# A change to a kernel

A Trainium2 kernel in raw Bass. Each change is traced through the code before it is run; then its result is given, and at the end why.

## The inputs

The reference program's inputs, by name, type and shape:

~~~text
x: float32 [2, 512, 128]
ctx_1024: float32 [2, 154, 128]
fside_Bx16xSxS2_0: float32 [2, 16, 512, 154]
fside_BxSxS2_0: float32 [2, 512, 154]
mask_BxS2_bk0: bool [2, 154]
mask_BxS2_ik0: int32 [2, 154]
g_xattn: float32 [4]
g_ffn: float32 [4]
L0_xattn_Wq: float32 [128, 1024]
L0_xattn_Wk: float32 [128, 1024]
L0_xattn_Wv: float32 [128, 1024]
L0_xattn_Wo: float32 [1024, 128]
L0_xattn_bo: float32 [128]
L0_ffn_router_w: float32 [32, 128]
L0_ffn_expert_weights: float32 [32, 128, 128]
L1_xattn_Wq: float32 [128, 128]
L1_xattn_bq: float32 [128]
L1_xattn_Wk: float32 [128, 128]
L1_xattn_bk: float32 [128]
L1_xattn_Wv: float32 [128, 128]
L1_xattn_bv: float32 [128]
L1_xattn_Wo: float32 [128, 128]
L1_xattn_bo: float32 [128]
L1_ffn_U1: float32 [128, 32]
L1_ffn_V1: float32 [32, 512]
L1_ffn_b1: float32 [512]
L1_ffn_U2: float32 [512, 32]
L1_ffn_V2: float32 [32, 128]
L1_ffn_b2: float32 [128]
L2_xattn_Wq: float32 [128, 128]
L2_xattn_bq: float32 [128]
L2_xattn_Wk: float32 [128, 128]
L2_xattn_bk: float32 [128]
L2_xattn_Wv: float32 [128, 128]
L2_xattn_bv: float32 [128]
L2_xattn_beta_risk: float32 []
L2_xattn_beta_prio: float32 []
L2_xattn_beta_impl: float32 []
L2_ffn_weight: float32 [128, 128]
L2_ffn_bias: float32 [128]
L3_xattn_q_w: float32 [128, 128]
L3_xattn_q_b: float32 [128]
L3_xattn_k_w: float32 [128, 128]
L3_xattn_k_b: float32 [128]
L3_xattn_v_w: float32 [128, 128]
L3_xattn_v_b: float32 [128]
L3_ffn_gate_w: float32 [16, 128]
L3_ffn_expert_bias: float32 [16]
L3_ffn_w1: float32 [16, 64, 128]
L3_ffn_b1: float32 [16, 64]
L3_ffn_w2: float32 [16, 128, 64]
L3_ffn_b2: float32 [16, 128]
L3_ffn_w3: float32 [16, 64, 128]
L3_ffn_b3: float32 [16, 64]
L3_ffn_sw1: float32 [128, 128]
L3_ffn_sb1: float32 [128]
L3_ffn_sw2: float32 [128, 128]
L3_ffn_sb2: float32 [128]
L3_ffn_sw3: float32 [128, 128]
L3_ffn_sb3: float32 [128]
~~~

## The kernel

This version passes the check below. Parts that the changes do not touch are left out, as marked.

~~~python
from contextlib import ExitStack
import concourse.bass as bass
from concourse import mybir
F32 = mybir.dt.float32
BF16 = mybir.dt.bfloat16
I32 = mybir.dt.int32
U32 = mybir.dt.uint32
U16 = mybir.dt.uint16
U8 = mybir.dt.uint8
ALU = mybir.AluOpType
ACT = mybir.ActivationFunctionType
AX = mybir.AxisListType
B, S, D, SK = 2, 512, 128, 154
KM, KR = 128, SK - 128
RR = 4 * KR
KP = 160
TILES = S // 128
HALVES = 16
HT = S
BR = 3
NP = 5
E0, E3 = 32, 16
F3N = 1 + E3 // 2
NB = 3
NEG = -1.0e30
KINDS = ["attn", "moe0", "attn", "lowrank", "attn2", "fp8", "attn", "moe3"]
UNITS = {0: 8, 2: 16, 6: 16}
LAGS = {0: (3, 5, 6, 8), 2: (3, 5, 8, 10), 6: (3, 5, 8, 10)}
PARTS = [(0, 0), (0, 1), (1, 0), (1, 1), (0, 2), (2, 0), (1, 2)]
CR = 16 * len(PARTS) + 1
def kind(q):
    return KINDS[q // 2]
def layer(q):
    return q // 4
# ... lines 35 to 67 left out
def unit(s, k):
    return 2 * s + k // UNITS[s], k % UNITS[s]
def tail_end(s):
    return UNITS[s] + LAGS[s][3]
def second_tail(s):
    return 21 if s == 0 else 2 * UNITS[s] + 2
def head_steps(q):
    k0 = q % 2 * UNITS[q // 2]
    return steps(q // 2, k0, k0 + 2)
def rest_steps(q, part):
    s, n = q // 2, UNITS[q // 2]
    if q % 2 == 0:
        cuts = (2, 4, 6, n) if s == 0 else (2, 5, 8, n)
    else:
        first = tail_end(s)
        cuts = (first, first + 2, first + 4, second_tail(s))
    return steps(s, cuts[part], cuts[part + 1])
def tail_steps(q):
    s, n = q // 2, UNITS[q // 2]
    return steps(s, n + 2, tail_end(s)) if q % 2 == 0 else steps(s, second_tail(s), n + tail_end(s))
def rest_units(part):
    return (range(2, 5), range(5, 8), range(8, 16))[part]
def walk(head, tail, stats, turn, project, rest):
    for part in (stats, turn, project):
        part(0)
    for q in range(HALVES):
        head(q)
        if q > 0:
            tail(q - 1)
        for i, part in enumerate((stats, turn, project)):
            if q + 1 < HALVES:
                part(q + 1)
            rest(q, i)
    tail(HALVES - 1)
PREP = [("k", 1), ("v", 1, 0), ("v", 1, 1), ("k", 3), ("v", 3, 0), ("v", 3, 1), ("k", 2), ("v", 2, 0), ("v", 2, 1)]
def moe3_units(part):
    return (range(1, 3), range(3, 5), range(5, F3N - 1))[part]
# ... lines 105 to 110 left out
    def of_steps(events):
        for what, q, n in events:
            if what == "transpose":
                keys.append(("t", q, n))
            if what == "turn sums":
                keys.append(("rt", q, n))
            if what == "expand":
                keys.append(("rx", q, n))
            if what == "finish":
                keys.append(("fin", q, n))
    def head(q):
        if kind(q) == "attn":
            of_steps(head_steps(q))
    def tail(q):
        if kind(q) == "attn":
            of_steps(tail_steps(q))
        elif kind(q) != "moe0":
            keys.append(("fin", q))
    def turn(q):
        keys.append(("ln", q))
    def project(q):
        if kind(q) in ("attn", "attn2") and q >= 2:
            keys.append(("q", q))
        elif kind(q) in ("moe0", "moe3"):
            keys.append(("logits", q))
        elif kind(q) == "lowrank":
            keys.append(("p1", q))
# ... lines 138 to 154 left out
def s_uses():
    keys = []
    for q in range(HALVES):
        n = {"attn": UNITS.get(q // 2), "moe0": 16, "lowrank": 2, "attn2": 1, "fp8": 0, "moe3": F3N}[kind(q)]
        keys += [(q, i) for i in range(n)]
    return keys
def build(nc, t, out):
    T_USE = {key: (i % 2, i // 2) for i, key in enumerate(t_uses())}
    S_USE = {key: (i % 2, i // 2) for i, key in enumerate(s_uses())}
    P_KEYS = [(q, n) for q in range(HALVES) for n in range(UNITS[q // 2] if kind(q) == "attn" else
                                                           1 if kind(q) == "attn2" else 0)]
    P_USE = {key: i for i, key in enumerate(P_KEYS)}
    M_USE = {key: i for i, key in enumerate((q, tt) for q in range(HALVES) if kind(q) == "attn" for tt in range(TILES))}
    O_KEYS = [(q, p) for q in range(HALVES) if kind(q) == "attn" for p in range(2)] + [(q, 0) for q in (14, 15)]
    O_USE = {key: i for i, key in enumerate(O_KEYS)}
    PAIR_USE = {key: i for i, key in enumerate((q, p) for q in (4, 5, 12, 13) for p in range(2))}
    P_READY = {8: 17, 9: 18}
    BIAS_USE = {key: i for i, key in enumerate((q, n) for q in (4, 5) for n in range(16))}
    with ExitStack() as ctx:
        def sb(name, shape, dt=F32):
            return ctx.enter_context(nc.sbuf_tensor(name, shape, dt))
        def ps(name, cols):
            return ctx.enter_context(nc.psum_tensor(name, [128, cols], F32))
        def sem(name):
            return ctx.enter_context(nc.semaphore(name))
# ... lines 180 to 191 left out
        rows = sb("rows", [1, 4 * 128])
# ... lines 193 to 229 left out
        ks = {1: sb("ks1", [128, 8, 2, B * SK], BF16),
              3: keyed[:, 2560:2560 + 2464].bitcast(BF16).rearrange("p (a h k) -> p a h k", a=8, h=2)}
# ... lines 232 to 235 left out
        tg_bias = sb("tg_bias", [128, D])
# ... lines 237 to 239 left out
        xnT = [sb(f"xnT{b}", [128, HT]) for b in range(B)]
        qT = sb("qT", [128, HT])
        parts = sb("parts", [128, 3, HT], BF16)
        left = sb("left", [128, HT])
# ... lines 244 to 262 left out
        qs = [early[:, 2 * i:2 * i + 2].rearrange("p i h c -> p (i h c)").bitcast(BF16).rearrange(
            "p (a c) -> p a c", a=8) for i in range(2)]
# ... lines 265 to 280 left out
        fq = work[:, 5120:6144].rearrange("p (n c) -> p n c", n=2)
# ... lines 282 to 285 left out
        x8 = work[:, 2048:2560].bitcast(BF16).rearrange("p (b c) -> p b c", b=B)
        am = sb("am", [128, 2])
        am2 = sb("am2", [2, 4])
        fsc = sb("fsc", [128, 8])
# ... lines 290 to 295 left out
        LOADS = ["const", "ctxT", "x", "wk0", "wv0", "wq0T", "wo0", "cols", "wide", "rows", "routerT", "w_exp0",
# ... lines 297 to 310 left out
        xn_ready = sem("xn_ready")
        xnT_ready = sem("xnT_ready")
        max_ready = sem("max_ready")
        bias_exp_done = sem("bias_exp_done")
        rsum_ready = sem("rsum_ready")
        probs_ready = sem("probs_ready")
        split = sem("split")
        q_stacked = [sem(f"q_stacked{i}") for i in range(4)]
        k_stacked = {i: sem(f"k_stacked{i}") for i in (1, 3)}
        ones_set = sem("ones_set")
        parts_saved = sem("parts_saved")
        sums_ready = sem("sums_ready")
        rexp_ready = sem("rexp_ready")
        exp_in = sem("exp_in")
        exp_out = sem("exp_out")
        gate_ready = sem("gate_ready")
        acc_first = sem("acc_first")
        mult_ready = sem("mult_ready")
        acc_added = sem("acc_added")
        acc_read = sem("acc_read")
# ... lines 331 to 335 left out
        quant_ready = sem("quant_ready")
        x_final = sem("x_final")
        stored = sem("stored")
        def t_bank(key):
            return psT[T_USE[key][0]]
        def wait_t_free(eng, key):
            i, n = T_USE[key]
            if n > 0:
                eng.wait_ge(t_free[i], n)
        def wait_t_full(eng, key):
            i, n = T_USE[key]
            eng.wait_ge(t_full[i], n + 1)
        def wait_t_read(eng, key):
            i, n = T_USE[key]
            eng.wait_ge(t_free[i], n + 1)
        def slot(q, n):
            return slot_view[:, S_USE[q, n][0]]
        def wait_s_free(eng, q, n):
            i, k = S_USE[q, n]
            if k > 0:
                eng.wait_ge(s_free[i], k)
        def wait_s_full(eng, q, n):
            i, k = S_USE[q, n]
            eng.wait_ge(s_full[i], k + 1)
        def wait_s_read(eng, q, n):
            i, k = S_USE[q, n]
            eng.wait_ge(s_free[i], k + 1)
        def wait_exp_done(eng, q, n):
            if layer(q) == 1:
                eng.wait_ge(bias_exp_done, BIAS_USE[q, n] + 1)
            elif kind(q) == "attn2":
                eng.wait_ge(exp_out, EXP_OUT[q])
            else:
                wait_s_read(eng, q, n)
        EXP_IN = {2: 1, 3: 2, 14: 3, 15: 4}
        EXP_OUT = {2: 1, 3: 2, 8: 3, 9: 4, 14: 5, 15: 6}
        STACKS = {("k", 1): 0, ("k", 3): 1, 4: 2, 5: 3, 12: 4, 13: 5}
        Q_STACK = {4: 0, 5: 1, 12: 2, 13: 3}
        LAST_STACK = {("k", 3): ("k", 1), 4: ("k", 3), 5: 4, 12: 5, 13: 12}
        def wait_stacked(eng, key):
            if key in Q_STACK:
                eng.wait_ge(q_stacked[Q_STACK[key]], 16 * len(PARTS))
            else:
                eng.wait_ge(k_stacked[key[1]], 16 * (2 * len(PARTS) + 1))
        X_SCALE = {0: 0, 1: 4, 2: 1, 3: 5, 4: 2, 5: 6, 6: 3, 7: 7}
        def turned_by(q, n):
            if layer(q) == 3:
                return "scalar" if n % 4 == 0 else "vector"
            if layer(q) == 1:
                return "vector" if n % 4 == 3 else "scalar"
            return "scalar" if n % 2 == 0 else "vector"
        def rem_turned_by(q):
            return "vector" if layer(q) == 3 else "scalar"
        def tile_of(q, n):
            return n // (UNITS[q // 2] // TILES), n % (UNITS[q // 2] // TILES)
# ... lines 391 to 411 left out
        def _(sp):
            def load(name, dst, src):
                sp.dma_start(dst, src).then_inc(loaded[name], 16)
            load("const", const[:, :], t["const"])
            load("ctxT", ctxT[:, :, :], t["ctxT"])
# ... lines 417 to 423 left out
            def load_bias(i):
                b, tt = i // TILES, i % TILES
                src = t["fside4"][b, :, 128 * tt:128 * tt + 128, :].rearrange("h p k -> p h k")
                sp.dma_start(bias1[:, i % BR, :, :], src).then_inc(bias_loaded[i], 16)
            for i in range(BR):
                load_bias(i)
            load("phi", phi[:, :, :], t["phi"].rearrange("(t p) k -> p t k", p=128))
            for name, dst in (("u1", u1), ("v1", v1), ("u2", u2), ("v2b", v2b), ("gate3T", gate3T),
                              ("b2_exp", b2_exp)):
                load(name, dst[:], t[name])
            def save_parts(key, n):
                sp.wait_ge(split, STACKS[key] + 1)
                if STACKS[key] > 0:
                    wait_stacked(sp, LAST_STACK[key])
                sp.dma_start(t["parts"][:, :, 0:n], parts[:, :, 0:n]).then_inc(parts_saved, 16)
                sp.wait_ge(parts_saved, 16 * (STACKS[key] + 1))
            def stack_keys(i):
                save_parts(("k", i), B * SK)
                src = t["parts"][:, :, 0:B * SK].rearrange("(a h d) n k -> h d a n k", h=2, d=8)
                for c, (_, part) in enumerate(PARTS):
                    for h in range(2):
                        r0 = 16 * c + 8 * h
                        sp.dma_start(ks[i][r0:r0 + 8, :, h, :], src[h, :, :, part, :]).then_inc(k_stacked[i], 16)
                sp.dma_start(ks[i][CR - 1:CR, :, :, :].rearrange("p a h k -> p (a h) k"),
                             mask_b[i][0:1, :].unsqueeze(1).broadcast_to([1, 16, B * SK])).then_inc(k_stacked[i], 16)
            def stack_queries(q):
                save_parts(q, HT)
                if q == 4:
                    sp.wait_ge(ones_set, 2)
                if q >= 12:
                    wait_s_full(sp, q - 8, UNITS[6] - 1)
                src = t["parts"][:, :, :].rearrange("(a r) n c -> r a n c", r=16)
                for c, (part, _) in enumerate(PARTS):
                    sp.dma_start(qs[q % 2][16 * c:16 * c + 16, :, :], src[:, :, part, :]).then_inc(
                        q_stacked[Q_STACK[q]], 16)
            sp.wait_ge(consts_ready, 1)
            stack_keys(1)
            stack_keys(3)
            stack_queries(4)
            wait_s_full(sp, 3, 15)
            for name, dst in (("w1T", w1T), ("w3T", w3T), ("w2T", w2T)):
                load(name, dst, t[name])
            for i in range(BR, 8):
                if i == BR + 2:
                    stack_queries(5)
                old = i - BR
                wait_s_read(sp, 4 + old // TILES, 4 * (old % TILES) + 3)
                load_bias(i)
            sp.wait_ge(am_ready, 1)
            load("pair_sel", pair_sel.bitcast(U16), t["pair_sel"])
            stack_queries(12)
            stack_queries(13)
            for b in range(B):
                sp.wait_ge(x_final, b + 1)
                sp.dma_start(out[b].rearrange("(t p) d -> p t d", p=128),
                             x[:, TILES * b:TILES * b + TILES, :]).then_inc(stored, 16)
            sp.wait_ge(stored, 32)
        @block.tensor
        def _(pe):
            mm = nc.tensor.matmul
            def begin_t(key):
                wait_t_free(pe, key)
                return t_bank(key)
            def end_t(ins, key):
                ins.then_inc(t_full[T_USE[key][0]], 1)
# ... lines 489 to 599 left out
            def turn_sums(q, p):
                key = ("rt", q, p)
                bank = begin_t(key)
                pe.wait_ge(sums_ready, PAIR_USE[q, p] + 1)
                for c in range(2):
                    last = nc.tensor.transpose(bank[0:16, 128 * c:128 * c + 128],
                                               pair_rsums[:, O_USE[q, p] % 2, c, :], ident)
                end_t(last, key)
            def expand(q, p):
                wait_t_read(pe, ("rt", q, p))
                key = ("rx", q, p)
                bank = begin_t(key)
                end_t(mm(bank[:, 0:256], head_sel, rT[:, :], start=True, stop=True), key)
# ... lines 613 to 644 left out
            def tokens_major(key, lhs_of, rhs):
                bank = begin_t(key)
                w = rhs.shape[1]
                for tt in range(TILES):
                    last = mm(bank[:, w * tt:w * tt + w], lhs_of(tt), rhs, start=True, stop=True)
                end_t(last, key)
            def expert_unit(q, n):
                tt, part = n // 4, n % 4
                wait_s_free(pe, q, n)
                sl = slot(q, n)
                for g in range(2):
                    e = 8 * part + 4 * g
                    last = mm(sl[:, 2 * g:2 * g + 2, :].rearrange("p g c -> p (g c)"),
                              xnT[q % 2][:, 128 * tt:128 * tt + 128],
                              w_exp0[:, e:e + 4, :].rearrange("p e d -> p (e d)"), start=True, stop=True)
                last.then_inc(s_full[S_USE[q, n][0]], 1)
            def lowrank_unit(q, n):
                wait_s_free(pe, q, n)
                sl = slot(q, n)
                for g in range(2):
                    c = 2 * n + g
                    last = mm(sl[:, 2 * g:2 * g + 2, :].rearrange("p g c -> p (g c)"), v1[:, 128 * c:128 * c + 128],
                              p1, start=True, stop=True)
                last.then_inc(s_full[S_USE[q, n][0]], 1)
            def moe3_unit(q, n):
                wait_s_free(pe, q, n)
                sl = slot(q, n)
                for g, w in enumerate((w1T, w3T)):
                    last = mm(sl[:, 2 * g:2 * g + 2, :].rearrange("p g c -> p (g c)"), w[:, n, :], xnT[q % 2][:, :],
                              start=True, stop=True)
                last.then_inc(s_full[S_USE[q, n][0]], 1)
            def gate_spread(q, n):
                key = ("gb", q, n)
                bank = begin_t(key)
                end_t(mm(bank[:, :], pair_sel[:, n - 1, :], gT_b, start=True, stop=True), key)
            def moe3_out(q, n):
                if n == 0:
                    wait_s_read(pe, q, 0)
                    pe.wait_ge(o_free, O_USE[q, 0])
                else:
                    wait_t_read(pe, ("gb", q, n))
                src = h3[:, 0, :] if n == 0 else hg[:, n % 2, :]
                last = mm(psO[:, :], w2T[:, n, :], src, start=n == 0, stop=n == F3N - 1)
                last.then_inc(o_full if n == F3N - 1 else y_done, 1)
            def project(q):
                b, k = q % 2, kind(q)
                pe.wait_ge(xnT_ready, q + 1)
                if k in ("attn", "attn2") and q >= 2:
                    key = ("q", q)
                    bank = begin_t(key)
                    w = {1: wq1, 2: wq2, 3: wq3}[layer(q)]
                    end_t(mm(bank[:, :], w, xnT[b][:, :], start=True, stop=True), key)
                elif k in ("moe0", "moe3"):
                    if q == 2:
                        pe.wait_ge(loaded["routerT"], 16)
                    if q == 14:
                        pe.wait_ge(loaded["gate3T"], 16)
                    tokens_major(("logits", q), lambda tt: xnT[b][:, 128 * tt:128 * tt + 128],
                                 (routerT if k == "moe0" else gate3T)[:, :])
                elif k == "lowrank":
                    if q == 6:
                        for n in ("u1", "v1", "u2", "v2b"):
                            pe.wait_ge(loaded[n], 16)
                    key = ("p1", q)
                    bank = begin_t(key)
                    end_t(mm(bank[0:32, :], u1[:, :], xnT[b][:, :], start=True, stop=True), key)
# ... lines 711 to 736 left out
            def turn(q):
                key = ("ln", q)
                bank = begin_t(key)
                pe.wait_ge(xn_ready, q + 1)
                for tt in range(TILES):
                    last = nc.tensor.transpose(bank[:, 128 * tt:128 * tt + 128], xn[:, tt, :], ident)
                end_t(last, key)
            def rest(q, part):
# ... lines 745 to 747 left out
                elif k == "moe0":
                    todo = PREP[3 * part:3 * part + 3] if q == 2 else []
                    if q == 2 and part == 0:
                        pe.wait_ge(loaded["sq"], 16)
                        pe.wait_ge(loaded["rows"], 16)
                    for n in rest_units(part):
                        expert_unit(q, n)
# ... lines 755 to 781 left out
                elif k == "moe3":
# ... lines 783 to 788 left out
                            last = nc.tensor.transpose(bank[0:3 * E3, 128 * tt:128 * tt + 128],
                                                       gate_parts[:, q % 2, tt, :], ident)
                        end_t(last, key)
                        wait_t_read(pe, key)
                        mm(psO[:, :], b2_exp[:, :], gT, start=False, stop=False)
                        gate_spread(q, 1)
                    for n in moe3_units(part):
                        moe3_unit(q, n + 1)
                        gate_spread(q, n + 1)
                        moe3_out(q, n)
            def tail(q):
                b, k = q % 2, kind(q)
                if k == "attn":
                    run_steps(tail_steps(q))
                elif k == "lowrank":
                    wait_t_read(pe, ("q1", q))
                    tokens_major(("fin", q), lambda tt: q1[:, 128 * tt:128 * tt + 128], v2b[:, :])
                elif k == "attn2":
                    wait_t_read(pe, ("main", q))
                    wait_t_read(pe, ("rem", q))
                    key = ("fin", q)
                    bank = begin_t(key)
                    for tt in range(TILES):
                        tok = slice(128 * tt, 128 * tt + 128)
                        mm(bank[:, tok], pT[:, 0, 0:2, :].rearrange("p a c -> p (a c)")[:, tok], v2m[:, b, :],
                           start=True, stop=False)
                        last = mm(bank[:, tok], pT[0:KR, 1, 0:2, :].rearrange("p a c -> p (a c)")[:, tok],
                                  v2r[:, b, :], start=False, stop=True)
                    end_t(last, key)
                elif k == "fp8":
                    pe.wait_ge(quant_ready, b + 2)
                    tokens_major(("fin", q), lambda tt: x8[:, b, 128 * tt:128 * tt + 128], w8[:, :])
                elif k == "moe3":
                    moe3_out(q, F3N - 1)
                    key = ("fin", q)
                    bank = begin_t(key)
                    pe.wait_ge(o_free, O_USE[q, 0] + 1)
                    for tt in range(TILES):
                        last = nc.tensor.transpose(bank[:, 128 * tt:128 * tt + 128], oT3[:, 128 * tt:128 * tt + 128],
                                                   ident)
                    end_t(last, key)
            prepare0()
            walk(head, tail, lambda q: None, turn, project, rest)
        @block.vector
        def _(dve):
            v = nc.vector
            chain = [0]
            def tick(ins):
                chain[0] += 1
                ins.then_inc(dve_done, 1)
            def settle():
                dve.wait_ge(dve_done, chain[0])
            def link(ins):
                tick(ins)
                settle()
            def copy(dst, src):
                return v.tensor_copy(dst, src)
            def free_t(ins, key):
                ins.then_inc(t_free[T_USE[key][0]], 1)
# ... lines 848 to 887 left out
            def stats_of(q):
# ... lines 889 to 898 left out
                settle()
                v.tensor_scalar(vareps[:, :], meanvar[:, :, 1], 1e-5, None, ALU.add).then_inc(eps_added, 1)
                dve.wait_ge(rstd_ready, q + 1)
                if q > 0:
                    wait_t_full(dve, ("ln", q - 1))
                for tt in range(TILES):
                    last = v.tensor_scalar(xn[:, tt, :], xs[:, tt, :], meanvar[:, tt, 0:1], rstd[:, tt:tt + 1],
                                           ALU.subtract, ALU.mult)
                last.then_inc(xn_ready, 1)
            def add_to_x(q, key, tiles, width):
                wait_t_full(dve, key)
                s = q // 2
                xs = x[:, tiles.start:tiles.stop, :].rearrange("p t d -> p (t d)")
                v.scalar_tensor_tensor(xs, t_bank(key)[:, 0:width], tg[:, X_SCALE[s]:X_SCALE[s] + 1], xs,
                                       ALU.mult, ALU.add).then_inc(t_free[T_USE[key][0]], 1)
                wait_t_read(dve, key)
            def maxima(q, n):
# ... lines 916 to 919 left out
                if layer(q) == 1:
# ... lines 921 to 926 left out
                    part = bias1[:, (TILES * b + tt) % BR, 4 * u:4 * u + 4, :]
                    v.tensor_tensor(scores_sb[:, use % NB, :, :], src, part, ALU.add).then_inc(
                        s_free[S_USE[q, n][0]], 1)
                    src = scores_sb[:, use % NB, :, :]
                    wait_s_read(dve, q, n)
                v.tensor_reduce(negmax[:, ring, :], src, AX.X, ALU.max, negate=True).then_inc(max_ready, 1)
            def reciprocals(q, n):
                ring = P_USE[q, n] % NP
                wait_exp_done(dve, q, n)
                v.reciprocal(rsums[:, ring, :], sums[:, ring, :]).then_inc(rsum_ready, 1)
            def pair_reciprocals(q, p):
                nu = UNITS[q // 2] // TILES
                wait_exp_done(dve, q, (p + 1) * 2 * nu - 1)
                use = O_USE[q, p]
                v.reciprocal(pair_rsums[:, use % 2], pair_sums[:, use % 2]).then_inc(sums_ready, 1)
            def scale_values(q, p):
                use = O_USE[q, p]
                dve.wait_ge(o_full, use + 1)
                dve.wait_ge(rexp_ready, PAIR_USE[q, p] + 1)
                v.tensor_tensor(oT[:, use % 2, :], psO[:, 0:256], rexp[:, use % 2, :], ALU.mult).then_inc(o_free, 1)
# ... lines 947 to 1016 left out
            def weigh(q, n):
# ... lines 1018 to 1027 left out
                else:
# ... lines 1029 to 1031 left out
                    dst, done = mult0[:, m % 2, :], s_free[S_USE[q, n][0]]
                v.tensor_tensor(dst.rearrange("p (g e d) -> p g e d", g=4, e=2), src, w, ALU.mult).then_inc(done, 1)
            def add_last(q, tt):
                tile = TILES * (q % 2) + tt
                m = 3 * tile + 2
                dve.wait_ge(acc_added, m)
                wait_s_read(dve, q, 4 * tt + 3)
                v.tensor_tensor(acc0[:, tile % 2, :], acc0[:, tile % 2, :], mult0[:, m % 2, :],
                                ALU.add).then_inc(acc_added, 1)
            def sum_experts(q, tt):
                tile = TILES * (q % 2) + tt
                dve.wait_ge(acc_added, 3 * tile + 3)
                settle()
                v.tensor_reduce(red0[:, :], acc0[:, tile % 2, :].rearrange("p (e d) -> p d e", e=8), AX.X,
                                ALU.add).then_inc(acc_read, 1)
                dve.wait_ge(acc_read, tile + 1)
                s = X_SCALE[q // 2]
                tick(v.scalar_tensor_tensor(x[:, tile, :], red0[:, :], tg[:, s:s + 1], x[:, tile, :],
                                            ALU.mult, ALU.add))
            def quantise(src, scale, tmp, dst, sig):
                link(v.tensor_scalar(tmp[0], src, scale, None, ALU.mult))
                link(v.tensor_scalar(tmp[1].bitcast(U32), tmp[0].bitcast(U32), 0x7F800000, None, ALU.bitwise_and))
                link(v.tensor_scalar(tmp[1], tmp[1], 2.0 ** -6, 1.5 * 2.0 ** 20, ALU.max, ALU.mult))
                link(v.tensor_tensor(tmp[0], tmp[0], tmp[1], ALU.add))
                v.tensor_tensor(dst, tmp[0], tmp[1], ALU.subtract).then_inc(sig, 1)
            def project(q):
                k = kind(q)
                if k in ("attn", "attn2") and q >= 2:
                    key = ("q", q)
                    wait_t_full(dve, key)
                    bias, dim = {1: (bq1, 8.0), 2: (bq2, 128.0), 3: (bq3, 8.0)}[layer(q)]
                    free_t(v.tensor_scalar(qT[:, :], t_bank(key)[:, :], bias, dim ** -0.5, ALU.add, ALU.mult), key)
                    if q in STACKS:
                        wait_t_read(dve, key)
                        dve.wait_ge(parts_saved, 16 * STACKS[q])
                        link(v.tensor_copy(parts[:, 0, :], qT[:, :]))
                        link(v.tensor_tensor(left[:, :], qT[:, :], parts[:, 0, :], ALU.subtract))
                        link(v.tensor_copy(parts[:, 1, :], left[:, :]))
                        v.tensor_tensor(parts[:, 2, :], left[:, :], parts[:, 1, :],
                                        ALU.subtract).then_inc(split, 1)
                elif k in ("moe0", "moe3"):
                    gating(q)
            def head(q):
                b, k = q % 2, kind(q)
                if k == "attn":
                    run_steps(head_steps(q))
                elif k == "moe0":
                    weigh(q, 0)
                elif k == "attn2":
# ... lines 1081 to 1084 left out
                    v.scalar_tensor_tensor(sc, phi[:, TILES * b:TILES * b + TILES, :], coef[:, 1:2],
                                           slot(q, 0)[:, :, 0:SK], ALU.mult, ALU.add).then_inc(
                        s_free[S_USE[q, 0][0]], 1)
                    wait_s_read(dve, q, 0)
# ... lines 1089 to 1091 left out
            def moe3_hidden(q, n):
                use = (q - 14) * F3N + n
                wait_s_full(dve, q, n)
                dve.wait_ge(silu_ready, use + 1)
                b3 = sb3 if n == 0 else eb3[:, n - 1:n]
                dst = h3[:, 0 if n == 0 else 1, :]
                if n == 0 and q == 15:
                    dve.wait_ge(y_done, F3N - 1)
                if n >= 2:
                    wait_t_read(dve, ("gb", q, n - 1))
                v.scalar_tensor_tensor(dst.rearrange("p (g c) -> p g c", g=2), slot(q, n)[:, 2:4, :], b3,
                                       a1[:, use % 2, :].rearrange("p (g c) -> p g c", g=2),
                                       ALU.add, ALU.mult).then_inc(s_free[S_USE[q, n][0]], 1)
                if n == 0:
                    return
                wait_s_read(dve, q, n)
                key = ("gb", q, n)
                wait_t_full(dve, key)
                if n >= 3:
                    dve.wait_ge(y_done, (q - 14) * (F3N - 1) + n - 1)
                elif n == 2 and q == 15:
                    dve.wait_ge(o_full, O_USE[14, 0] + 1)
                free_t(v.tensor_tensor(hg[:, n % 2, :], dst, t_bank(key)[:, :], ALU.mult), key)
            def rest(q, part):
# ... lines 1116 to 1130 left out
                elif q == 10 and part == 2:
# ... lines 1132 to 1135 left out
                    settle()
                    v.tensor_tensor(am[:, 0:1], fsc[:, 0:1], fsc[:, 1:2], ALU.max).then_inc(am_ready, 1)
                    key = ("amax_t", q)
                    wait_t_full(dve, key)
# ... lines 1140 to 1145 left out
                    wait_t_read(dve, key)
                    link(v.reciprocal(fsc[:, 2:4], fsc[:, 2:4]))
                    link(v.tensor_scalar(fsc[:, 4:6], fsc[:, 2:4], 448.0, None, ALU.mult))
                    link(v.tensor_tensor(fsc[:, 6:7], fsc[:, 4:5], fsc[:, 5:6], ALU.mult))
                    link(v.reciprocal(fsc[:, 7:8], fsc[:, 6:7]))
                    s = X_SCALE[5]
                    link(v.tensor_tensor(fsc[:, 6:7], fsc[:, 7:8], tg[:, s:s + 1], ALU.mult))
                    quantise(w_fp8, fsc[:, 5:6], (fq[:, 0, 0:128], fq[:, 1, 0:128]), w8[:, :], quant_ready)
                    dve.wait_ge(quant_ready, 1)
                    for i in range(B):
                        quantise(xnT[i][:, :], fsc[:, 4:5], (fq[:, 0, :], fq[:, 1, :]), x8[:, i, :], quant_ready)
                        dve.wait_ge(quant_ready, i + 2)
                elif k == "moe3":
                    for n in (0, *moe3_units(0)) if part == 0 else moe3_units(part):
                        moe3_hidden(q, n)
            def tail(q):
                b, k = q % 2, kind(q)
                half = range(TILES * b, TILES * b + TILES)
                if k == "attn":
                    run_steps(tail_steps(q))
                elif k == "moe0":
                    add_last(q, TILES - 1)
                    sum_experts(q, TILES - 1)
                elif k == "fp8":
                    key = ("fin", q)
                    wait_t_full(dve, key)
                    xs = x[:, half.start:half.stop, :]
                    free_t(v.scalar_tensor_tensor(xs.rearrange("p t d -> p (t d)"), t_bank(key)[:, :], fsc[:, 6:7],
                                                  xs.rearrange("p t d -> p (t d)"), ALU.mult, ALU.add), key)
                    wait_t_read(dve, key)
                    link(v.tensor_tensor(xs, xs, tg_bias[:, :].unsqueeze(1).broadcast_to([128, TILES, D]), ALU.add))
                elif k == "moe3":
                    moe3_hidden(q, F3N - 1)
                    key = ("fin", q)
                    wait_t_full(dve, key)
                    s = X_SCALE[7]
                    xs = x[:, half.start:half.stop, :].rearrange("p t d -> p (t d)")
                    v.scalar_tensor_tensor(xs, t_bank(key)[:, :], tg[:, s:s + 1], xs, ALU.mult,
                                           ALU.add).then_inc(x_final, 1)
                    if b == 0:
                        dve.wait_ge(x_final, 1)
                        free_t(v.memset(am2[0:1, 0:1], 0.0), key)
                else:
                    add_to_x(q, ("fin", q), half, 512)
# ... lines 1190 to 1193 left out
        def _(act):
            a = nc.scalar.activation
            def copy(dst, src):
                return a(dst, src, ACT.Copy)
            def free_t(ins, key):
                ins.then_inc(t_free[T_USE[key][0]], 1)
            def load(name, dst, src):
                act.dma_start(dst, src).then_inc(loaded[name], 16)
            load("x", x[:, :, :], t["x"].rearrange("(t p) d -> p t d", p=128))
            load("wide", wide[:, :], t["wide"].broadcast_to([128, 155]))
# ... lines 1204 to 1226 left out
                    free_t(copy(vo_rem[0:RR, b, :, :].rearrange("p u d -> p (u d)"), t_bank(key)[0:RR, 0:256]), key)
            def prepare(key):
                wait_t_full(act, key)
                bank, i = t_bank(key), key[1]
                if key[0] == "k":
                    if i == 2:
                        last = a(kT2[:, :, :].rearrange("p b k -> p (b k)"), bank[:, 0:B * KP], ACT.Identity, bias=bk2)
                    else:
                        if i == 3:
                            act.wait_ge(split, 1)
                        last = a(left[:, 0:B * SK].rearrange("p (b k) -> p b k", b=B),
                                 bank[:, 0:B * KP].rearrange("p (b k) -> p b k", b=B)[:, :, 0:SK],
                                 ACT.Identity, bias=bk1 if i == 1 else bk3)
                else:
                    b = key[2]
                    if i == 2:
                        copy(v2m[:, b, :], bank[:, 0:128])
                        last = copy(v2r[:, b, :], bank[0:KR, 128:256])
                    else:
# ... lines 1246 to 1252 left out
            def turn(q):
                key = ("ln", q)
                wait_t_full(act, key)
                copy(xnT[q % 2][:, :], t_bank(key)[:, :]).then_inc(xnT_ready, 1)
                act.wait_ge(xnT_ready, q + 1)
                free_t(copy(spare[:, 0:1], t_bank(key)[:, 0:1]), key)
            def exps(q, n):
                ring = P_USE[q, n] % NP
                if P_USE[q, n] >= NP:
                    old = P_KEYS[P_USE[q, n] - NP]
                    wait_t_full(act, ("t", *old) if kind(old[0]) == "attn" else ("rem", old[0]))
                act.wait_ge(max_ready, P_USE[q, n] + 1)
                if layer(q) == 1:
# ... lines 1266 to 1304 left out
            def gate_exp(q):
                act.wait_ge(exp_in, EXP_IN[q])
                ne = E0 if q < 4 else E3
                a(ex[:, :, 0:ne], lsel[:, :, 0:ne] if q < 4 else lg[:, :, 0:ne], ACT.Exp,
                  scale=1.0 if q < 4 else -1.0).then_inc(exp_out, 1)
# ... lines 1310 to 1322 left out
            def silu(q, n):
                use = (q - 14) * F3N + n
                wait_s_full(act, q, n)
                if use >= 2:
                    wait_s_read(act, q if n >= 2 else q - 1, n - 2 if n >= 2 else n - 2 + F3N)
                b1 = sb1 if n == 0 else eb1[:, n - 1:n]
                a(a1[:, use % 2, :].rearrange("p (g c) -> p g c", g=2), slot(q, n)[:, 0:2, :], ACT.Silu,
                  bias=b1).then_inc(silu_ready, 1)
            def project(q):
                if kind(q) in ("moe0", "moe3"):
                    gate_exp(q)
                elif kind(q) == "lowrank":
                    key = ("p1", q)
                    wait_t_full(act, key)
                    free_t(copy(p1, t_bank(key)[0:32, :]), key)
            def head(q):
                k = kind(q)
                if k == "attn":
                    run_steps(head_steps(q))
                elif k == "attn2":
                    exps(q, 0)
                elif k == "moe0":
                    weigh(q, 1)
                elif q == 6:
                    a(q1[32:33, :], xnT[0][32:33, :], ACT.Identity, scale=0.0, bias=1.0)
            def tail(q):
                k = kind(q)
                if k == "attn":
                    run_steps(tail_steps(q))
                elif k == "moe3":
                    silu(q, F3N - 1)
                    act.wait_ge(o_full, O_USE[q, 0] + 1)
                    a(oT3, psO[:, :], ACT.Identity, bias=sb2).then_inc(o_free, 1)
# ... lines 1356 to 1398 left out
        def _(pool):
# ... lines 1400 to 1402 left out
            g.memset(ks[1][:, :, :, :], 0.0)
            chain = [0]
            def link(ins):
                chain[0] += 1
                ins.then_inc(pool_done, 1)
                pool.wait_ge(pool_done, chain[0])
            def split_keys(i):
                n = B * SK
                if i == 3:
                    pool.wait_ge(parts_saved, 16)
                rem = left[:, 0:n]
                link(g.tensor_copy(parts[:, 0, 0:n], rem))
                link(g.tensor_tensor(rem, rem, parts[:, 0, 0:n], ALU.subtract))
                link(g.tensor_copy(parts[:, 1, 0:n], rem))
                g.tensor_tensor(parts[:, 2, 0:n], rem, parts[:, 1, 0:n], ALU.subtract).then_inc(split, 1)
            def normalise(q, n):
                i = P_USE[q, n]
                pool.wait_ge(rsum_ready, P_READY.get(q, i + 1))
                p = probs[:, i % NP, :, :]
                g.tensor_tensor(p, p, rsums[:, i % NP, :].unsqueeze(1).broadcast_to([128, SK, 4]),
                                ALU.mult).then_inc(probs_ready, 1)
            def run_steps(events):
                for what, q, n in events:
                    if what == "normalise":
                        normalise(q, n)
            def stats_of(q):
                pool.wait_ge(eps_added, q + 1)
                g.tensor_tensor(rstd[:, :], vareps[:, :], expo[:, :], ALU.pow).then_inc(rstd_ready, 1)
            def add_quarters(q, first, last):
                for n in range(first, last):
# ... lines 1433 to 1436 left out
                    m = 3 * tile + part - 1
                    wait_s_read(pool, q, 4 * tt)
                    wait_s_read(pool, q, n)
                    if m > 0:
                        pool.wait_ge(acc_added, m)
                    g.tensor_tensor(acc0[:, tile % 2, :], acc0[:, tile % 2, :], mult0[:, m % 2, :],
                                    ALU.add).then_inc(acc_added, 1)
            def head(q):
                k = kind(q)
                if k == "attn":
                    run_steps(head_steps(q))
                elif k == "attn2":
                    normalise(q, 0)
                elif k == "moe0":
                    add_quarters(q, 0, 2)
            def tail(q):
                if kind(q) == "attn":
                    run_steps(tail_steps(q))
            def rest(q, part):
                if kind(q) == "attn":
                    run_steps(rest_steps(q, part))
                    if q == 1 and part == 2:
                        wait_t_full(pool, ("vr", 1))
                        pool.wait_ge(probs_ready, P_USE[1, 7] + 1)
                        pool.wait_ge(rstd_ready, 3)
                        for b in range(B):
                            g.memset(qs[b][96:128, :, :], 1.0).then_inc(ones_set, 1)
                            pool.wait_ge(ones_set, b + 1)
                elif kind(q) == "moe0":
                    if q == 2 and part == 0:
                        pool.wait_ge(o_full, O_USE[1, 1] + 1)
                        g.memset(vm[1][:, :, :, :], 0.0)
                        g.memset(ks[3][:, :, :, :], 0.0)
# ... lines 1470 to 1472 left out
                    if q == 2 and part < 2:
                        i = 2 * part + 1
                        wait_t_read(pool, ("k", i))
                        split_keys(i)
            walk(head, tail, stats_of, lambda q: None, lambda q: None, rest)
def kernel(**inputs):
# ... lines 1479 to 1482 left out
    def heads(w):
        return w.reshape(128, 8, 128)
    ctx_pad = np.zeros((128, B, KP), np.float32)
    ctx_pad[:, :, :SK] = i["ctx_1024"].transpose(2, 0, 1)
    const = np.concatenate([
        np.eye(128), (np.arange(128)[:, None] % 32 // 8 == np.arange(4)[None, :]),
        np.tile(np.arange(E0), (128, TILES)), np.tile(np.arange(E3), (128, TILES)), np.ones((128, 128)),
# ... lines 1490 to 1494 left out
    def hidden_major(w, shared):
        both = np.concatenate([shared[None], w.reshape(E3 // 2, 128, 128)])
        return both.transpose(2, 0, 1)
    arrays = {
# ... lines 1499 to 1528 left out
        "b2_exp": np.tile(i["L3_ffn_b2"], (3, 1)),
# ... lines 1530 to 1532 left out
    t = {k[3:]: nc.dram_tensor(k, v.shape, mybir.dt.from_np(v.dtype), kind="ExternalInput").ap()
         for k, v in arrays.items()}
    t["parts"] = nc.dram_tensor("parts_scratch", (128, 3, HT), BF16, kind="Internal").ap()
    out = nc.dram_tensor("out_x", (B, S, D), F32, kind="ExternalOutput").ap()
# ... lines 1537 to 1540 left out
~~~

## The check

Each version is built for the chip and then run in the instruction-level simulator with its race detector on. The run must end, and the outputs must be finite and agree with the reference within bounds. A version can fail by a data race, a semaphore race, a deadlock, NaN or inf, wrong values, a read of memory that it has not written, or a refusal by the build. The simulator fills memory that was never written with NaN and refuses most reads of bytes that still belong to an earlier tile. The race detector takes semaphore waits and drains, with what follows from them, as order. Queue order serves between TensorE's matmuls and transposes, except in the row-tile case below; on another engine it does not order a compute instruction's write after an earlier compute instruction's read, whatever the distance. It also counts as data races, when nothing orders them, two engines on one PSUM bank and 32-partition quadrant, reads included; two matmuls from different row tiles of one tiling mode into one bank and quadrant; and two Pool instructions in which different Q7 cores both read or both write the same 16 partitions, the cores being counted from each operand's start partition. A wait on an engine's compute instruction covers its earlier compute instructions. Most reads of SBUF or PSUM bytes last written under another tensor's name are refused, padding included.

## Change 1, to the kernel above

~~~diff
--- before.py
+++ after.py
@@ -318,7 +318,7 @@
         q_stacked = [sem(f"q_stacked{i}") for i in range(4)]
         k_stacked = {i: sem(f"k_stacked{i}") for i in (1, 3)}
         ones_set = sem("ones_set")
-        parts_saved = sem("parts_saved")
+        parts_saved = [sem(f"parts_saved{i}") for i in range(3)]
         sums_ready = sem("sums_ready")
         rexp_ready = sem("rexp_ready")
         exp_in = sem("exp_in")
@@ -431,31 +431,35 @@
             for name, dst in (("u1", u1), ("v1", v1), ("u2", u2), ("v2b", v2b), ("gate3T", gate3T),
                               ("b2_exp", b2_exp)):
                 load(name, dst[:], t[name])
-            def save_parts(key, n):
-                sp.wait_ge(split, STACKS[key] + 1)
-                if STACKS[key] > 0:
-                    wait_stacked(sp, LAST_STACK[key])
-                sp.dma_start(t["parts"][:, :, 0:n], parts[:, :, 0:n]).then_inc(parts_saved, 16)
-                sp.wait_ge(parts_saved, 16 * (STACKS[key] + 1))
+            def stack(key, n, rows):
+                signal = k_stacked[key[1]] if key in (("k", 1), ("k", 3)) else q_stacked[Q_STACK[key]]
+                for part in range(3):
+                    sp.wait_ge(split, 3 * STACKS[key] + part + 1)
+                    if part == 0 and STACKS[key] > 0:
+                        wait_stacked(sp, LAST_STACK[key])
+                    sp.dma_start(t["parts"][:, part, 0:n], parts[:, part, 0:n]).then_inc(parts_saved[part], 16)
+                    if part > 0:
+                        read_parts(key, part - 1, rows, signal)
+                read_parts(key, 2, rows, signal)
+            def read_parts(key, part, rows, signal):
+                sp.wait_ge(parts_saved[part], 16 * (STACKS[key] + 1))
+                for dst, src in rows(part):
+                    sp.dma_start(dst, src).then_inc(signal, 16)
             def stack_keys(i):
-                save_parts(("k", i), B * SK)
                 src = t["parts"][:, :, 0:B * SK].rearrange("(a h d) n k -> h d a n k", h=2, d=8)
-                for c, (_, part) in enumerate(PARTS):
-                    for h in range(2):
-                        r0 = 16 * c + 8 * h
-                        sp.dma_start(ks[i][r0:r0 + 8, :, h, :], src[h, :, :, part, :]).then_inc(k_stacked[i], 16)
+                stack(("k", i), B * SK, lambda part: [
+                    (ks[i][16 * c + 8 * h:16 * c + 8 * h + 8, :, h, :], src[h, :, :, part, :])
+                    for c, of in enumerate(PARTS) if of[1] == part for h in range(2)])
                 sp.dma_start(ks[i][CR - 1:CR, :, :, :].rearrange("p a h k -> p (a h) k"),
                              mask_b[i][0:1, :].unsqueeze(1).broadcast_to([1, 16, B * SK])).then_inc(k_stacked[i], 16)
             def stack_queries(q):
-                save_parts(q, HT)
                 if q == 4:
                     sp.wait_ge(ones_set, 2)
                 if q >= 12:
                     wait_s_full(sp, q - 8, UNITS[6] - 1)
                 src = t["parts"][:, :, :].rearrange("(a r) n c -> r a n c", r=16)
-                for c, (part, _) in enumerate(PARTS):
-                    sp.dma_start(qs[q % 2][16 * c:16 * c + 16, :, :], src[:, :, part, :]).then_inc(
-                        q_stacked[Q_STACK[q]], 16)
+                stack(q, HT, lambda part: [(qs[q % 2][16 * c:16 * c + 16, :, :], src[:, :, part, :])
+                                           for c, of in enumerate(PARTS) if of[0] == part])
             sp.wait_ge(consts_ready, 1)
             stack_keys(1)
             stack_keys(3)
@@ -795,7 +799,8 @@
                     for n in moe3_units(part):
                         moe3_unit(q, n + 1)
                         gate_spread(q, n + 1)
-                        moe3_out(q, n)
+                        if n > 1:
+                            moe3_out(q, n - 1)
             def tail(q):
                 b, k = q % 2, kind(q)
                 if k == "attn":
@@ -819,6 +824,7 @@
                     pe.wait_ge(quant_ready, b + 2)
                     tokens_major(("fin", q), lambda tt: x8[:, b, 128 * tt:128 * tt + 128], w8[:, :])
                 elif k == "moe3":
+                    moe3_out(q, F3N - 2)
                     moe3_out(q, F3N - 1)
                     key = ("fin", q)
                     bank = begin_t(key)
@@ -1054,8 +1060,15 @@
                 link(v.tensor_scalar(tmp[1], tmp[1], 2.0 ** -6, 1.5 * 2.0 ** 20, ALU.max, ALU.mult))
                 link(v.tensor_tensor(tmp[0], tmp[0], tmp[1], ALU.add))
                 v.tensor_tensor(dst, tmp[0], tmp[1], ALU.subtract).then_inc(sig, 1)
+            def quantise_x(i):
+                quantise(xnT[i][:, :], fsc[:, 4:5], (fq[:, 0, :], fq[:, 1, :]), x8[:, i, :], quant_ready)
+                dve.wait_ge(quant_ready, i + 2)
             def project(q):
                 k = kind(q)
+                if k == "fp8":
+                    dve.wait_ge(xn_ready, q + 1)
+                    xs = x[:, TILES * (q % 2):TILES * (q % 2) + TILES, :]
+                    tick(v.tensor_tensor(xs, xs, tg_bias[:, :].unsqueeze(1).broadcast_to([128, TILES, D]), ALU.add))
                 if k in ("attn", "attn2") and q >= 2:
                     key = ("q", q)
                     wait_t_full(dve, key)
@@ -1063,10 +1076,13 @@
                     free_t(v.tensor_scalar(qT[:, :], t_bank(key)[:, :], bias, dim ** -0.5, ALU.add, ALU.mult), key)
                     if q in STACKS:
                         wait_t_read(dve, key)
-                        dve.wait_ge(parts_saved, 16 * STACKS[q])
-                        link(v.tensor_copy(parts[:, 0, :], qT[:, :]))
+                        for saved in parts_saved:
+                            dve.wait_ge(saved, 16 * STACKS[q])
+                        v.tensor_copy(parts[:, 0, :], qT[:, :]).then_inc(split, 1)
+                        dve.wait_ge(split, 3 * STACKS[q] + 1)
                         link(v.tensor_tensor(left[:, :], qT[:, :], parts[:, 0, :], ALU.subtract))
-                        link(v.tensor_copy(parts[:, 1, :], left[:, :]))
+                        v.tensor_copy(parts[:, 1, :], left[:, :]).then_inc(split, 1)
+                        dve.wait_ge(split, 3 * STACKS[q] + 2)
                         v.tensor_tensor(parts[:, 2, :], left[:, :], parts[:, 1, :],
                                         ALU.subtract).then_inc(split, 1)
                 elif k in ("moe0", "moe3"):
@@ -1152,9 +1168,9 @@
                     link(v.tensor_tensor(fsc[:, 6:7], fsc[:, 7:8], tg[:, s:s + 1], ALU.mult))
                     quantise(w_fp8, fsc[:, 5:6], (fq[:, 0, 0:128], fq[:, 1, 0:128]), w8[:, :], quant_ready)
                     dve.wait_ge(quant_ready, 1)
-                    for i in range(B):
-                        quantise(xnT[i][:, :], fsc[:, 4:5], (fq[:, 0, :], fq[:, 1, :]), x8[:, i, :], quant_ready)
-                        dve.wait_ge(quant_ready, i + 2)
+                    quantise_x(0)
+                elif q == 11 and part == 0:
+                    quantise_x(1)
                 elif k == "moe3":
                     for n in (0, *moe3_units(0)) if part == 0 else moe3_units(part):
                         moe3_hidden(q, n)
@@ -1169,11 +1185,11 @@
                 elif k == "fp8":
                     key = ("fin", q)
                     wait_t_full(dve, key)
+                    settle()
                     xs = x[:, half.start:half.stop, :]
                     free_t(v.scalar_tensor_tensor(xs.rearrange("p t d -> p (t d)"), t_bank(key)[:, :], fsc[:, 6:7],
                                                   xs.rearrange("p t d -> p (t d)"), ALU.mult, ALU.add), key)
                     wait_t_read(dve, key)
-                    link(v.tensor_tensor(xs, xs, tg_bias[:, :].unsqueeze(1).broadcast_to([128, TILES, D]), ALU.add))
                 elif k == "moe3":
                     moe3_hidden(q, F3N - 1)
                     key = ("fin", q)
@@ -1233,7 +1249,7 @@
                         last = a(kT2[:, :, :].rearrange("p b k -> p (b k)"), bank[:, 0:B * KP], ACT.Identity, bias=bk2)
                     else:
                         if i == 3:
-                            act.wait_ge(split, 1)
+                            act.wait_ge(split, 3)
                         last = a(left[:, 0:B * SK].rearrange("p (b k) -> p b k", b=B),
                                  bank[:, 0:B * KP].rearrange("p (b k) -> p b k", b=B)[:, :, 0:SK],
                                  ACT.Identity, bias=bk1 if i == 1 else bk3)
@@ -1409,11 +1425,14 @@
             def split_keys(i):
                 n = B * SK
                 if i == 3:
-                    pool.wait_ge(parts_saved, 16)
+                    for saved in parts_saved:
+                        pool.wait_ge(saved, 16)
                 rem = left[:, 0:n]
-                link(g.tensor_copy(parts[:, 0, 0:n], rem))
+                g.tensor_copy(parts[:, 0, 0:n], rem).then_inc(split, 1)
+                pool.wait_ge(split, 3 * STACKS["k", i] + 1)
                 link(g.tensor_tensor(rem, rem, parts[:, 0, 0:n], ALU.subtract))
-                link(g.tensor_copy(parts[:, 1, 0:n], rem))
+                g.tensor_copy(parts[:, 1, 0:n], rem).then_inc(split, 1)
+                pool.wait_ge(split, 3 * STACKS["k", i] + 2)
                 g.tensor_tensor(parts[:, 2, 0:n], rem, parts[:, 1, 0:n], ALU.subtract).then_inc(split, 1)
             def normalise(q, n):
                 i = P_USE[q, n]
~~~

### Trace

1. The diff, hunk by hunk.
   - `parts_saved` becomes three semaphores, one per part.
   - SP: `save_parts` is replaced by `stack`/`read_parts`. It touches `split`, `parts_saved[part]`, `t["parts"]`, `ks`, `qs`, `k_stacked` and `q_stacked`. The waits on `ones_set` and `s_full` move ahead of the saves.
   - PE `rest` for moe3: `moe3_out` lags by one more unit. PE `tail` gains `moe3_out(q, F3N - 2)`. Both touch `hg`, psO, `y_done` and the t banks.
   - DVE: `quantise_x` is factored out, and `project` adds `tg_bias` to x for fp8.
   - DVE `project` on stacked queries: `split` is raised three times.
   - DVE `rest`: half 1 is quantised at q=11 part 0 (`x8`, `fq`, `xnT[1]`).
   - DVE fp8 `tail`: `settle()` comes first and the bias add goes away.
   - ACT waits `split` 3. Pool `split_keys` raises `split` three times.

2. Values of `split`. The stacks are k1=0, k3=1, q4=2, q5=3, q12=4, q13=5. Pool raises 1..3 and 4..6, DVE raises 7..9, and so on up to 18. Could DVE's 7th meet a wait for 4 to 6? DVE first waits for all three `parts_saved` at 32. `parts_saved[2]` reaches 32 only after SP saw `split` 6. Likewise Pool's 4th follows `parts_saved` 16 on all three, so `split` is already 3. Each wait has exactly one increment that completes it.

3. Overwriting `parts` and `left`. For k3, Pool waits for 16 on every part before writing `parts[:, 0]`. For q4, DVE waits for 32. Within one key, SP reads `parts[:, 0]` while `parts[:, 1]` is written, and those bytes differ. ACT rewrites `left` for k3 after `act.wait_ge(split, 3)`, which is Pool's last read of `left` for k1. A wait of 1 would have been early, but the line was altered. On Pool, the subtraction that reads `parts[:, 0]` comes after `pool.wait_ge(split, 1)` for k1 and 4 for k3. The third instruction comes after 2 and 5. The ordering that the dropped links gave is kept, and `chain` counts only what still passes through `link`.

4. The scratch in DRAM. For k3, SP waits `wait_stacked(("k", 1))` = 16*15 = 240 at part 0, before any new save. All 14 part reads and the mask have then landed. Does the new grouping still give 14? The second member of PARTS is 0 three times, 1 twice and 2 twice: 7, times two halves is 14. For the queries the first member is 0 for (0,0), (0,1), (0,2), 1 for (1,0), (1,1), (1,2), and 2 for (2,0): 7, hence 112. Both totals match `wait_stacked`.
   Read after write: `read_parts` waits `parts_saved[part]` at 16*(stack+1). The Trainium skill (DMA: Bandwidth & Descriptors) warns that two DMAs in flight on one semaphore can fill each other's count. Here part p of the next key is issued only after part p of this key was awaited, so each semaphore has one DMA in flight. The save of part 1 overlaps the reads of part 0, but the middle index differs, so the elements are disjoint.

5. Moved SP waits. Can `ones_set` 2 ahead of the q4 saves close a cycle? Pool sets it in rest(1, 2), before any `split_keys`, and needs only attn work of q=1. For q=12 and 13 the wait is for the last scores of 4 and 5, far earlier than `project(12)`. No cycle. The DMA into `qs` rows 96..111 still follows the memset to 1.0, and row 112 keeps it. `ks[3]` is cleared by Pool in rest(2, 0), before its 4th `split`, so the earlier first read into `ks[3]` is still ordered.

6. moe3 counts, F3N=9. The units are (1,2), (3,4), (5,6,7). The loop now issues out(1) to out(6), for n=2..7, and the tail issues 7 and 8. Out(0) lies in the part left out, and the bias matmul follows. `y_done` still gets eight per half and `o_full` one.

7. Does the lag deadlock against the two-deep `hg`? hidden(n) for n>=3 waits `y_done` n-1, that is out(0..n-2). The full key order in `t_uses` is left out; the issue order on PE gives gb1, gb2, gb3, ln15, gb4, gb5, logits15, gb6, gb7, gb8.
   - n=2: unit 3 and gb3 need hidden(1), then out(1) is issued.
   - n=3: gb4 shares a bank with gb3, so it needs hidden(3), which needs `y_done` 2. Out(0) and out(1) are issued already. Then comes out(2).
   - n=5: gb6 shares with gb5 and needs hidden(5), which needs `y_done` 4. Out(3) was issued at n=4. This is the tightest place, and it holds by exactly one.
   - n=7: unit 8 and gb8 need hidden(6), `y_done` 5; out(4) was issued at n=5.
   - tail: out(7) needs hidden(7), `y_done` 6. Out(8) needs hidden(8), `y_done` 7, with out(6) issued at n=7.
   DVE's gating(15) needs logits, whose bank waits for hidden(4), `y_done` 3. Out(2) is already issued, so this closes too.

8. Reuse of `hg` and `h3` across halves. hidden(15, 0) waits `y_done` 8, so out(14, 7), the last reader of `hg[1]`, is done. hidden(15, 2) writes `hg[0]` after `o_full` of 14, which is out(14, 8). hidden(15, 3) waits 10, which is out(15, 1). No overwrite is loose.

9. Quantising half 1 later. Who overwrites `xnT[1]`? ACT turn(13), after PE's ln 13, which waits `xn_ready` 14. DVE's stats(13) runs in the q=12 round, after rest(11, 0) with `dve.wait_ge(quant_ready, 3)`. `xnT[0]` falls to turn(12), whose stats come after rest(10, 2), where half 0 is still quantised. PE tail(10) wants `quant_ready` 2 and tail(11) wants 3, raised before DVE reaches the q=12 round. `fq` is rewritten after `quant_ready` 2 was awaited. Other users of `work` are partly left out, but the q=12 attention starts only after DVE's project(12), which follows rest(11, 0).

10. Bias add earlier. project(10) runs in the q=9 round after tail(8) and stats(10); project(11) runs in the q=10 round after tail(9) and stats(11). Would it corrupt the layer norm? `dve.wait_ge(xn_ready, q + 1)` holds it until xn was computed from x. The add has `tick` only, and the next use of that half of x is tail(q), where `settle()` now stands before the `scalar_tensor_tensor`. stats(12) reads half 0 after tail(10) and `wait_t_read`. The sum is the same but for rounding.

11. Who writes `tg_bias`, and before project(10)? The writer is in lines left out. The first read moves from the q=11 round to the q=9 round. Nothing printed puts the writer later, nor shows it earlier. This stays open and carries no finding.

12. Legality: each save is a [128, n] slice, same dtype both sides. No new operand touches PSUM from Pool or DMA, and two semaphores are added.

13. Forecast: no printed line fails. The riskiest new accesses are the early add into x, closed by the `xn_ready` wait and the tail's `settle()`, and the `hg` lag, closed by `y_done` with out(n-2) already issued. The residual doubt is the unseen writer of `tg_bias`.

Verdict before the run: it passes the check (chance of passing: 80 in 100).

### Result

The version passed the check.

## Why change 1 passed

A near version failed with a data race:

~~~text
RaceCondition: Single-core race (core 0)
WRITE(left) without proper synchronization with prior op READ(left) which is Pool instruction #39, but this WRITE is only synchronized with Pool instructions through #36.
Prior Instruction I-4679 :  PL TensorTensor wait:S[split]>=2 out=[dt.bfloat16@parts_set+1024:[[1536, 128], [1, 308]]] in=[dt.float32@left_set:[[512, 128], [1, 308]], dt.bfloat16@parts_set+512:[[1536, 128], [1, 308]]] op=AluOpType.subtract  update:S[split]++1
[cut]
~~~

From that version to this one:

~~~diff
--- before.py
+++ after.py
@@ -1067,4 +1067,5 @@
                 k = kind(q)
                 if k == "fp8":
+                    dve.wait_ge(xn_ready, q + 1)
                     xs = x[:, TILES * (q % 2):TILES * (q % 2) + TILES, :]
                     tick(v.tensor_tensor(xs, xs, tg_bias[:, :].unsqueeze(1).broadcast_to([128, TILES, D]), ALU.add))
@@ -1249,5 +1250,5 @@
                     else:
                         if i == 3:
-                            act.wait_ge(split, 1)
+                            act.wait_ge(split, 3)
                         last = a(left[:, 0:B * SK].rearrange("p (b k) -> p b k", b=B),
                                  bank[:, 0:B * KP].rearrange("p (b k) -> p b k", b=B)[:, :, 0:SK],
~~~

The easiest place to break is `left`, which Pool reads while splitting the keys and ACT then rewrites for the second key stack. The change raises `split` three times per stack instead of once, so the old threshold 1 changes meaning. It used to mark Pool's last subtraction; now it marks only `g.tensor_copy(parts[:, 0, 0:n], rem).then_inc(split, 1)`. Here the line reads `act.wait_ge(split, 3)`, and the third increment belongs to the subtraction into `parts[:, 2, 0:n]`, Pool's last reader of `left` for that stack.

The near version kept `act.wait_ge(split, 1)`. Its message names an unordered WRITE(left) against Pool instruction #39, with synchronization only through #36. The reader shown waits `S[split]>=2`, reads `left` and the middle part of `parts`, writes the third part and raises `split`: exactly the last of the four Pool instructions, the second subtraction. Three instructions back is the first copy, which is what a wait for 1 covers. The writer's half of the message is cut, so the ACT write is the likely partner. The rule is the check's: semaphore waits and drains, with what follows from them, are order, and a wait on an engine's compute instruction covers that one and its earlier compute instructions, not later ones.

The near version also lacked `dve.wait_ge(xn_ready, q + 1)` before the in-place bias add to x. Its run stopped on `left`, so what that omission alone does is not run.

On a chip. No chip run of this version is shown, and a pass in the simulator leaves that open.

The trace in hindsight. The forecast was right. Step 3 decided it: it ties `act.wait_ge(split, 3)` to Pool's last read of `left` and says a wait of 1 would be early, as the near version's message confirms. Step 10 names the other line that differs, the `xn_ready` wait.

Recounted: 14 part reads plus the mask give 240; the queries give 7 DMAs and 112; six stacks give `split` 18; eight `y_done` per half. In step 7, hidden(5) needs `y_done` 4, met by out(3) at n=4.

One sentence of step 3 is false: the instruction after the waits for 2 and 5 is the fourth, the subtraction into `parts[:, 2, 0:n]`. The third, the copy into `parts[:, 1, 0:n]`, follows a `link` wait on `pool_done` and raises `split` to 2 or 5 itself. In step 5, the setting of `ones_set` needs more than attention work of q=1: `pool.wait_ge(rstd_ready, 3)` also needs the statistics of q=2. In step 7, the place at n=5 has no spare `y_done`, and n=3 is as tight: it needs two and has two. The conclusions of these steps stand. Steps 6 and 7 rest on left-out lines for out(0) and the key order, and step 9 for other users of `work`. The open doubt of step 11, who writes `tg_bias` before its earlier first read, is settled for the simulator by the pass.

To carry over. When one semaphore increment per job is split into several, recompute every wait on that semaphore on every engine, and check that waits guarding buffer reuse still name the last reader's increment.
